# A change to a kernel

A Trainium2 kernel in raw Bass. Each change is traced through the code before it is run; then its result is given, and at the end why.

## The inputs

The reference program's inputs, by name, type and shape:

~~~text
x: float32 [16, 64, 128]
ctx_768: float32 [16, 64, 96]
L0_attn_Wq: float32 [128, 128]
L0_attn_bq: float32 [128]
L0_attn_Wk: float32 [128, 128]
L0_attn_bk: float32 [128]
L0_attn_Wv: float32 [128, 128]
L0_attn_bv: float32 [128]
L0_attn_Wo: float32 [128, 128]
L0_attn_bo: float32 [128]
L0_xattn_Wq: float32 [128, 512]
L0_xattn_Wk: float32 [96, 512]
L0_xattn_Wv: float32 [96, 512]
L0_xattn_Wo: float32 [512, 128]
L0_xattn_bo: float32 [128]
L0_ffn_gate_w: float32 [128, 8]
L0_ffn_exp_gate: float32 [8, 128, 176]
L0_ffn_exp_up: float32 [8, 128, 176]
L0_ffn_exp_down: float32 [8, 176, 128]
L0_ffn_sh_gate: float32 [2, 128, 176]
L0_ffn_sh_up: float32 [2, 128, 176]
L0_ffn_sh_down: float32 [2, 176, 128]
~~~

## The kernel

This version passes the check below. Parts that the changes do not touch are left out, as marked.

~~~python
from contextlib import ExitStack
import numpy as np
import concourse.bass as bass
from concourse import mybir
P = 128
B, S, D = 16, 64, 128
T = B * S
NT = T // P
HALF = T // 2
TPH = NT // 2
BPH = B // 2
H1, D1 = 16, 8
G, HG = 4, 4
H2, D2 = 8, 64
HP = H2 // 2
DC = 96
E, F, NSH = 8, 176, 2
FT = (E + NSH) * F
KT = -(-FT // P)
RT = E * F // P
assert RT * P == E * F
EPS = 1e-5
SCALE1, SCALE2 = D1 ** -0.5, D2 ** -0.5
NU1, NU = 16, 24
BLK = 8
WLO = 32
ORDER = list(range(RT, KT)) + list(range(RT)) + list(range(RT)) + list(range(RT, KT))
MISC = (["ln1_0", "q_0", "k_0", "ln1_1", "q_1", "k_1", "v_0", "cv_0", "cv_1", "q_2", "k_2", "v_1",
# ... lines 29 to 33 left out
LN = ["ln1_0", "ln1_1", "ln2_0", "ln2_1", "ln3_0", "ln3_1"]
def decoder_layer(nc, x, ctxT, attn_w, attn_b, bias_rows, xw_q, xw_k, xw_v, xw_o, gate_w, w_gate, w_up,
                  w_down, consts, rope, selector, out):
    f32, f16, i32 = mybir.dt.float32, mybir.dt.float16, mybir.dt.int32
    ALU, ACT, AX = mybir.AluOpType, mybir.ActivationFunctionType, mybir.AxisListType
    ctx = ExitStack()
    with ctx:
        def sb(name, shape, dt=f32):
            return ctx.enter_context(nc.sbuf_tensor(name, shape, dt))
        def sem(name):
            return ctx.enter_context(nc.semaphore(name))
# ... lines 45 to 57 left out
        CH = H2 * D2
# ... lines 59 to 70 left out
        mask_h2 = consts_sb[:, D + HG:D + HG + 2]
        mask_g = consts_sb[:, D + HG + 2:D + HG + 2 + G]
        tri = consts_sb[:, D + HG + 2 + G:D + HG + 2 + G + E * E]
        ones_h = consts_sb[:, D + HG + 2 + G + E * E:].rearrange("p (a c) -> p a c", a=2)
        rope_sb = sb("rope_sb", [D, 2, S])
        sel_sb = sb("sel_sb", [P, RT * P], f16)
        QT = 4 * S
        t12 = sb("t12", [D, 2 * HALF])
        OT = t12
        qkr = sb("qkr", [D, 2 * HALF])
        qr, kr = (qkr[:, :].rearrange("p (r k t) -> p r k t", r=2, k=2)[:, :, i, :] for i in range(2))
        qG = sb("qG", [D, G, T])
        kM = sb("kM", [D, B, HG, S])
        VM = sb("VM", [P, 2, NT, G, 2, 32])
        kxM = sb("kxM", [P, HP, B, 2, S])
        Vx = sb("Vx", [P, B, HP, D2])
        qx = qG
        mx = sb("mx", [P, 2, BLK])
        NE = 4
# ... lines 90 to 92 left out
        rs = sb("rs", [P, NE, BLK])
        rsum = sb("rsum", [P, QT])
        NPT = 6
        PT = sb("PT", [P, NPT, BLK * S])
# ... lines 97 to 114 left out
        wT = sb("wT", [P, T], f16)
        ffn = qG[:, :, :].rearrange("p g t -> p (g t)").rearrange("p (n t) -> p n t", t=HALF)
        sg, hu, hh = ffn[:, 0:2, :], ffn[:, 2:4, :], ffn[:, 4:6, :]
        hs = ffn[:, 6:8, :].bitcast(f16).rearrange("p r (i t) -> p r i t", i=2)
        raw = qG[:, :, :].rearrange("p g t -> p (g t)")
        attn_raw, xwq_raw = raw[:, 0:5 * D], raw[:, 5 * D:5 * D + CH]
        yT = qkr[:, HALF:]
        y_sb = x2_sb
        bank = [ctx.enter_context(nc.psum_tensor(f"bank{i}", [P, 512], f32)) for i in range(8)]
        sbank = lambda u: bank[u % 3]
        tbank = lambda u: bank[3 + u % 2]
        kxbank = lambda i: bank[min(3 + i, 5)]
        pvb = bank[5]
        gbank = lambda u: bank[u % 2]
        ubank = lambda u: bank[2 + u % 2]
        wbank = bank[4]
        ld = {n: sem(f"ld_{n}") for n in ("x0", "x1", "ctx", "aw", "wo", "ab", "rows", "xq", "xk", "xv", "xo", "gw",
                                          "cst", "rope", "sel")}
        chunk_in = [sem(f"chunk_in{i}") for i in range(2)]
        chunk_hi = sem("chunk_hi")
        chunk_lo = sem("chunk_lo")
        aw_hi, aw_lo = sem("aw_hi"), sem("aw_lo")
        padded = sem("padded")
        zeroed = sem("zeroed")
        dve_c = sem("dve_c")
        pool_c = sem("pool_c")
        act_c = sem("act_c")
        misc_full = [sem(f"misc_full{i}") for i in range(2)]
        misc_free = [sem(f"misc_free{i}") for i in range(2)]
        gw_split = sem("gw_split")
        kx_full, kx_free = sem("kx_full"), sem("kx_free")
        xn_ready = sem("xn_ready")
        var_ready = sem("var_ready")
        rstd_ready = sem("rstd_ready")
        xnT_hi = sem("xnT_hi")
        rot_ready = sem("rot_ready")
        q_masked = sem("q_masked")
        k_masked = sem("k_masked")
        vm_ready = sem("vm_ready")
        s_full = sem("s_full")
        s_sub = sem("s_sub")
        e_ready = sem("e_ready")
        r_ready = sem("r_ready")
        p_ready = sem("p_ready")
        t_full = sem("t_full")
        t_copied = sem("t_copied")
        pv_full = sem("pv_full")
        pv_copied = sem("pv_copied")
        ot_ready = sem("ot_ready")
        cv_ready = sem("cv_ready")
        qx_ready = sem("qx_ready")
        xb_ready = sem("xb_ready")
        lsft_ready, lex_ready = sem("lsft_ready"), sem("lex_ready")
        wte_ready = sem("wte_ready")
        g_full, u_full, w_full = sem("g_full"), sem("u_full"), sem("w_full")
        sg_ready = sem("sg_ready")
        hu_ready = sem("hu_ready")
        h_ready = sem("h_ready")
        h_hi = sem("h_hi")
        h_lo = sem("h_lo")
        down_done = sem("down_done")
        yT_ready = sem("yT_ready")
        y_ready = sem("y_ready")
        stored = sem("stored")
        def misc(name):
            i = MISC.index(name)
            return i % 2, i // 2
        def misc_claim(pe, name):
            b, n = misc(name)
            if n:
                pe.wait_ge(misc_free[b], n)
            return bank[6 + b], misc_full[b]
        def misc_read(eng, name):
            b, n = misc(name)
            eng.wait_ge(misc_full[b], n + 1)
            return bank[6 + b], misc_free[b]
        def routed_before(u):
            return sum(k < RT for k in ORDER[:u])
        def rows(k):
            return min(P, FT - k * P)
        CHUNKS = []
# ... lines 196 to 201 left out
        CHUNK_AT = [3, 4, 5, 6, 10, 11, 12, 13, 14, 20, 21, 22, 23]
# ... lines 203 to 205 left out
        def landed(eng, c):
            eng.wait_ge(chunk_in[c % 2], 16 * (c // 2 + 1))
        block = ctx.enter_context(nc.Block())
        @block.sync
        def _(sp):
            def load(name, dst, src):
                sp.dma_start(dst, src).then_inc(ld[name], 16)
            def load_x(hf):
                sp.dma_start(x_sb[:, hf * TPH:(hf + 1) * TPH, :],
                             x[hf * HALF:(hf + 1) * HALF].rearrange("(n p) d -> p n d", p=P)).then_inc(ld[f"x{hf}"], 16)
# ... lines 216 to 221 left out
            load("xq", xwq_raw, xw_q)
            load("rows", rows_sb[:], bias_rows.unsqueeze(0).broadcast_to([P, 2, D]))
            load("wo", wo_sb[:], attn_w[:, 5, :])
            load("xo", xwo_sb[:], xw_o)
            load("gw", gate_raw[:], gate_w)
            load("sel", sel_sb[:], selector)
            for c, (src, _, r, cols) in enumerate(CHUNKS):
                if c >= 2:
                    sp.wait_ge(chunk_lo, c - 1)
                dst = stage[c % 2][0:r, 0:cols.stop - cols.start]
                if len(src.shape) == 3:
                    dst = dst.rearrange("p (k d) -> p k d", d=D)
                sp.dma_start(dst, src).then_inc(chunk_in[c % 2], 16)
            for hf in range(2):
                sp.wait_ge(y_ready, hf + 1)
                sp.dma_start(out[hf * HALF:(hf + 1) * HALF].rearrange("(n p) d -> p n d", p=P),
                             y_sb[:, hf * TPH:(hf + 1) * TPH, :]).then_inc(stored, 16)
            sp.wait_ge(stored, 32)
        @block.gpsimd
        def _(pool):
            def rest(dst, src, k):
                pool.wait_ge(aw_hi, k)
                nc.gpsimd.tensor_tensor(dst[1], src, dst[0], ALU.subtract).then_inc(aw_lo, 1)
            def inverse_std(k):
                pool.wait_ge(var_ready, k + 1)
                if k >= 2:
                    pool.wait_ge(xn_ready, k - 1)
                nc.gpsimd.tensor_scalar(ve[:, k % 2, :], mv[:, k % 2, :, 1], EPS, None, ALU.add).then_inc(pool_c, 1)
                pool.wait_ge(pool_c, k + 2)
                nc.gpsimd.tensor_tensor(rstd[:, k % 2, :], ve[:, k % 2, :], minus_half[:],
                                        ALU.pow).then_inc(rstd_ready, 1)
            def rotated(quad):
                for name in "qk":
                    b, n = misc(f"{name}_{quad}")
                    pool.wait_ge(misc_free[b], n + 1)
                pool.wait_ge(q_masked, G * (quad - 1))
                t = t12[:, :].rearrange("p (k i t) -> p k i t", k=2, i=2)
                nc.gpsimd.tensor_tensor(qkr[:, quad % 2 * HALF:(quad % 2 + 1) * HALF].rearrange(
                    "p (k t) -> p k t", k=2), t[:, :, 0, :], t[:, :, 1, :], ALU.add).then_inc(rot_ready, 1)
            def mask_k(quad):
                pool.wait_ge(rot_ready, quad + 1)
                nc.gpsimd.tensor_tensor(
                    kM[:, 4 * quad:4 * quad + 4],
                    kr[:, quad % 2, :].rearrange("p (b t) -> p b t", t=S).unsqueeze(2).broadcast_to([D, 4, HG, S]),
                    mask_h4.unsqueeze(1).unsqueeze(3).broadcast_to([D, 4, HG, S]), ALU.mult).then_inc(k_masked, 1)
            def split_chunk(c):
                _, dst, r, cols = CHUNKS[c]
                pool.wait_ge(chunk_hi, c + 1)
                nc.gpsimd.tensor_tensor(dst[0:r, 1, cols], stage[c % 2][0:r, 0:cols.stop - cols.start],
                                        dst[0:r, 0, cols], ALU.subtract).then_inc(chunk_lo, 1)
            def split_h(u):
                r = rows(ORDER[u])
                pool.wait_ge(h_hi, u + 1)
                nc.gpsimd.tensor_tensor(hs[0:r, u % 2, 1, :], hh[0:r, u % 2, :], hs[0:r, u % 2, 0, :],
                                        ALU.subtract).then_inc(h_lo, 1)
            def divide(u):
                pool.wait_ge(r_ready, u - NU1 + 1)
                v = ex[:, u % NE, :].rearrange("p (c t) -> p c t", t=S)
                nc.gpsimd.tensor_tensor(v, v, rs[:, u % NE, :].unsqueeze(2).broadcast_to([P, BLK, S]),
                                        ALU.mult).then_inc(p_ready, 1)
            def x2_bias(hf):
                b, n = misc(f"wo_{hf}")
                pool.wait_ge(misc_free[b], n + 1)
                tl = slice(hf * TPH, (hf + 1) * TPH)
                nc.gpsimd.tensor_tensor(x2b_sb[:, tl, :], x2_sb[:, tl, :],
                                        rows_sb[:, 1:2, :].broadcast_to([P, TPH, D]), ALU.add).then_inc(xb_ready, 1)
            nc.gpsimd.memset(minus_half[:], -0.5).then_inc(pool_c, 1)
            pool.wait_ge(pool_c, 1)
            inverse_std(0)
            rest([attn_w_sb[:, i].rearrange("p k d -> p (k d)") for i in range(2)], attn_raw, 1)
            inverse_std(1)
            rest([xwq_sb[:, i] for i in range(2)], xwq_raw, 2)
            nc.gpsimd.memset(VM[:], 0.0).then_inc(zeroed, 1)
            nc.gpsimd.memset(wT[:], 0.0).then_inc(zeroed, 1)
            pool.wait_ge(ld["rows"], 16)
            pool.wait_ge(xn_ready, 2)
            nc.gpsimd.tensor_tensor(xb_sb[:], x_sb[:], rows_sb[:, 0:1, :].broadcast_to([P, NT, D]),
                                    ALU.add).then_inc(xb_ready, 1)
            nc.gpsimd.memset(PTx[:], 0.0).then_inc(zeroed, 1)
            rotated(2)
            mask_k(2)
            for c in range(3):
                split_chunk(c)
            rotated(3)
            mask_k(3)
            for c in range(3, 8):
                split_chunk(c)
            inverse_std(2)
            split_chunk(8)
            x2_bias(0)
            for u in range(NU1, NU):
                divide(u)
                if u == 17:
                    inverse_std(3)
                if u == 19:
                    x2_bias(1)
                if u == 23:
                    inverse_std(4)
                if 20 <= u <= 23:
                    split_chunk(u - 11)
            for u in range(2 * KT - 2):
                split_h(u)
                if u == 0:
                    inverse_std(5)
        @block.scalar
        def _(act):
            def copy_kx(i):
                hp, hf = i % HP, i // HP
                if hf == 0:
                    act.wait_ge(kx_full, i + 1)
                    ps, free = kxbank(i), kx_free
                else:
                    ps, free = misc_read(act, f"kx_{i}")
                if i == 0:
                    act.wait_ge(ld["cst"], 16)
                src = ps[:, :].rearrange("p (b t) -> p b t", t=S)
                for j in range(2):
                    ins = nc.scalar.activation(kxM[:, hp, hf * BPH:(hf + 1) * BPH, j, :], src, ACT.Copy,
                                               scale=mask_h2[:, j:j + 1])
                ins.then_inc(free, 1)
            def split_weights(dst, src, name):
                act.wait_ge(ld[name], 16)
                nc.scalar.copy(dst, src).then_inc(aw_hi, 1)
            def chunk_float16(c):
                _, dst, r, cols = CHUNKS[c]
                landed(act, c)
                nc.scalar.copy(dst[0:r, 0, cols], stage[c % 2][0:r, 0:cols.stop - cols.start]).then_inc(chunk_hi, 1)
            def copy_xnT(stage, hf):
                ps, _ = misc_read(act, f"ln{stage}_{hf}")
                nc.scalar.copy(xnT[:, 0, hf * HALF:(hf + 1) * HALF], ps[:, :]).then_inc(xnT_hi, 1)
            def copy_v(hf):
                if hf == 0:
                    act.wait_ge(zeroed, 1)
                ps, free = misc_read(act, f"v_{hf}")
                for b2 in range(2):
                    for h2 in range(2):
                        src = ps[b2 * S:(b2 + 1) * S, :].rearrange("p (n a h d) -> p n a h d", a=2, h=2, d=D1)[:, :, :, h2, :]
                        dst = VM[h2 * S:(h2 + 1) * S, b2, hf * TPH:(hf + 1) * TPH].rearrange(
                            "p n g a c -> p (n g) a c")
                        for a in range(2):
                            col = (2 * a + h2) * D1
                            ins = nc.scalar.copy(dst[:, :, a, col:col + D1], src[:, :, a, :])
                ins.then_inc(free, 1)
            def mask_q(quad):
                act.wait_ge(rot_ready, quad + 1)
                if quad == 0:
                    act.wait_ge(aw_lo, 2)
                for g in range(G):
                    nc.scalar.activation(qG[:, g, quad * QT:(quad + 1) * QT], qr[:, quad % 2, :], ACT.Copy,
                                         scale=mask_g[:, g:g + 1]).then_inc(q_masked, 1)
            def exponentials(u):
                act.wait_ge(s_sub, u + 1)
                if u >= NE:
                    act.wait_ge(t_full, u - NE + 1)
                nc.scalar.activation(ex[:, u % NE, :], sh[:, u % 2, :], ACT.Exp,
                                     scale=SCALE1 if u < NU1 else SCALE2).then_inc(e_ready, 1)
            def copy_t(u):
                act.wait_ge(t_full, u + 1)
                if u < NU1:
                    if u >= NPT:
                        act.wait_ge(pv_full, (u - NPT) // 4 + 1)
                    nc.scalar.copy(PT[:, u % NPT, :], tbank(u)[:, :]).then_inc(t_copied, 1)
                else:
                    if u == NU1:
                        act.wait_ge(zeroed, 3)
                    if u >= NU1 + 2:
                        act.wait_ge(pv_full, 4 + u - 2 - NU1 + 1)
                    src = tbank(u)[:, :].rearrange("p (c s) -> p c s", s=S)
                    for j in range(2):
                        r = slice(j * S, (j + 1) * S)
                        ins = nc.scalar.copy(PTx[r, u % 2, :, j, :], src[r])
                    ins.then_inc(t_copied, 1)
            def copy_cv(p):
                ps, free = misc_read(act, f"cv_{p}")
                for b2 in range(2):
                    for h2 in range(2):
                        src = ps[b2 * S:(b2 + 1) * S, :].rearrange("p (n h d) -> p n h d", h=2, d=D2)[:, :, h2, :]
                        ins = nc.scalar.copy(Vx[h2 * S:(h2 + 1) * S, 2 * p + b2, :, :], src)
                ins.then_inc(free, 1)
            def bias_ot(quad):
                act.wait_ge(pv_copied, quad + 1)
                o = OT[:, quad * QT:(quad + 1) * QT]
                nc.scalar.activation(o, o, ACT.Identity, bias=attn_b_sb[:, 4:5]).then_inc(ot_ready, 1)
            def copy_xq(hf):
                act.wait_ge(s_full, NU1 if hf else NU1 // 2)
                for hp in range(HP):
                    ps, free = misc_read(act, f"xq_{hf}_{hp}")
                    nc.scalar.copy(qx[:, hp, hf * HALF:(hf + 1) * HALF], ps[:, :]).then_inc(free, 1)
            def copy_otx(p):
                act.wait_ge(pv_full, 4 + p + 1)
                if p >= 2:
                    b, n = misc(f"xwo_{p - 2}")
                    act.wait_ge(misc_full[b], n + 1)
                nc.scalar.copy(OTx[:, p % 2, :, :].rearrange("p k s -> p (k s)"), pvb[:, :]).then_inc(pv_copied, 1)
            def router_exp(hf):
                act.wait_ge(lsft_ready, hf + 1)
                if hf:
                    act.wait_ge(wte_ready, hf)
                nc.scalar.activation(lex[:], lsft[:], ACT.Exp).then_inc(lex_ready, 1)
            def silu(u):
                r = rows(ORDER[u])
                act.wait_ge(g_full, u + 1)
                if u >= 2:
                    act.wait_ge(hu_ready, u - 1)
                nc.scalar.activation(sg[0:r, u % 2, :], gbank(u)[0:r, :], ACT.Silu).then_inc(sg_ready, 1)
            def h_float16(u):
                r = rows(ORDER[u])
                act.wait_ge(h_ready, u + 1)
                if u >= 2:
                    act.wait_ge(down_done, u - 1)
                nc.scalar.copy(hs[0:r, u % 2, 0, :], hh[0:r, u % 2, :]).then_inc(h_hi, 1)
            def copy_yT(hf):
                act.wait_ge(down_done, KT * (hf + 1))
                if hf:
                    b, n = misc("y_0")
                    act.wait_ge(misc_full[b], n + 1)
                nc.scalar.copy(yT, pvb[:, :]).then_inc(yT_ready, 1)
            act.dma_start(ctxT_sb[0:DC, :], ctxT).then_inc(ld["ctx"], 16)
            act.dma_start(consts_sb[:], consts).then_inc(ld["cst"], 16)
            act.dma_start(attn_b_sb[:], attn_b).then_inc(ld["ab"], 16)
            split_weights(attn_w_sb[:, 0].rearrange("p k d -> p (k d)"), attn_raw, "aw")
            copy_xnT(1, 0)
            split_weights(xwq_sb[:, 0], xwq_raw, "xq")
            copy_kx(0)
            copy_kx(1)
            copy_xnT(1, 1)
            mask_q(0)
            copy_kx(2)
            for j in range(NU + 4):
                if j == 16:
                    copy_t(14)
                    copy_t(15)
                if j == 18:
                    copy_t(16)
                if j == 19:
                    copy_xnT(2, 1)
                if j < NU:
                    exponentials(j)
                if j == 17:
                    bias_ot(3)
                if j == 0:
                    copy_v(0)
                    mask_q(1)
                if j in (1, 2):
                    copy_cv(j - 1)
                if j in (9, 12):
                    bias_ot(j // 3 - 3)
                if j == 16:
                    bias_ot(2)
                if 2 <= j < NU + 2 and not 16 <= j <= 19:
                    copy_t(j - 2)
                if j == 4:
                    mask_q(2)
                if j == 3:
                    copy_kx(3)
                if j == 5:
                    copy_v(1)
                if j in (8, 11):
                    copy_cv((j - 2) // 3)
                if j == 9:
                    mask_q(3)
                if j == 14:
                    copy_xnT(2, 0)
                if j == 15:
                    copy_kx(4)
                    copy_xq(0)
                if j == 16:
                    copy_kx(5)
                if j == 17:
                    copy_kx(6)
                if j == 18:
                    copy_kx(7)
                if j == 19:
                    copy_t(17)
                if j == 25:
                    copy_xnT(3, 0)
                if j - 3 >= NU1 and j - 3 < NU:
                    copy_otx(j - 3 - NU1)
                if j == 19:
                    copy_cv(4)
                    copy_cv(5)
                    copy_xq(1)
                    copy_cv(6)
                if j == 20:
                    copy_cv(7)
                if j == 27:
                    router_exp(0)
                if j in CHUNK_AT:
                    chunk_float16(CHUNK_AT.index(j))
# ... lines 511 to 523 left out
        def _(dve):
            chain = [0]
            def link(ins):
                chain[0] += 1
                ins.then_inc(dve_c, 1)
                dve.wait_ge(dve_c, chain[0])
            def statistics(k, src):
                hf = k % 2
                for n in range(TPH):
                    ins = nc.vector.bn_stats(st[:, n, :], src[:, hf * TPH + n, :])
                link(ins)
                for n in range(TPH):
                    ins = nc.vector.bn_aggr(mv[:, hf, n, :], st[:, n, :])
                ins.then_inc(var_ready, 1)
                dve.wait_ge(var_ready, k + 1)
            def normalise(k, src):
                hf = k % 2
                dve.wait_ge(rstd_ready, k + 1)
                if k >= 2:
                    b, n = misc(LN[k - 2])
                    dve.wait_ge(misc_full[b], n + 1)
                for n in range(TPH):
                    ins = nc.vector.tensor_scalar(xn_sb[:, hf, n, :], src[:, hf * TPH + n, :], mv[:, hf, n, 0:1],
                                                  rstd[:, hf, n:n + 1], ALU.subtract, ALU.mult)
                ins.then_inc(xn_ready, 1)
            def rest_xnT(k):
                tok = slice(k % 2 * HALF, (k % 2 + 1) * HALF)
                ps, free = misc_read(dve, LN[k])
                dve.wait_ge(xnT_hi, k + 1)
                nc.vector.tensor_tensor(xnT[:, 1, tok], ps[:, :], xnT[:, 0, tok], ALU.subtract).then_inc(free, 1)
            def rotate(quad, names="qk"):
                if quad == 0:
                    dve.wait_ge(ld["rope"], 16)
                    dve.wait_ge(ld["ab"], 16)
                if quad >= 1:
                    dve.wait_ge(rot_ready, quad)
                for k, name in ((0, "q"), (1, "k")):
                    if name not in names:
                        continue
                    ps, free = misc_read(dve, f"{name}_{quad}")
                    for i in range(2):
                        ins = nc.vector.scalar_tensor_tensor(
                            t12[:, (2 * k + i) * QT:(2 * k + i + 1) * QT].rearrange("p (b s) -> p b s", s=S),
                            ps[:, i * QT:(i + 1) * QT].rearrange("p (b s) -> p b s", s=S),
                            attn_b_sb[:, 2 * k + i:2 * k + i + 1],
                            rope_sb[:, i:i + 1, :].broadcast_to([D, 4, S]), ALU.add, ALU.mult)
                    ins.then_inc(free, 1)
                if quad >= 2:
                    return
                for name in "qk":
                    b, n = misc(f"{name}_{quad}")
                    dve.wait_ge(misc_free[b], n + 1)
                t = t12[:, :].rearrange("p (k i t) -> p k i t", k=2, i=2)
                nc.vector.tensor_tensor(qkr[:, quad % 2 * HALF:(quad % 2 + 1) * HALF].rearrange(
                    "p (k t) -> p k t", k=2), t[:, :, 0, :], t[:, :, 1, :], ALU.add).then_inc(rot_ready, 1)
                dve.wait_ge(rot_ready, quad + 1)
            def mask_k(quad):
                if quad == 0:
                    dve.wait_ge(ld["cst"], 16)
                for i in range(HG):
                    ins = nc.vector.tensor_scalar(kM[:, 4 * quad:4 * quad + 4, i, :],
                                                  kr[:, quad % 2, :].rearrange("p (b t) -> p b t", t=S),
                                                  mask_h4[:, i:i + 1], None, ALU.mult)
                ins.then_inc(k_masked, 1)
                dve.wait_ge(k_masked, quad + 1)
            def shift(u):
                dve.wait_ge(s_full, u + 1)
                v = sbank(u)[:, :].rearrange("p (c t) -> p c t", t=S)
                link(nc.vector.reduce_max(mx[:, u % 2, :], v, AX.X))
                if u >= 2:
                    dve.wait_ge(e_ready, u - 1)
                nc.vector.tensor_tensor(sh[:, u % 2, :].rearrange("p (c t) -> p c t", t=S), v,
                                        mx[:, u % 2, :].unsqueeze(2).broadcast_to([P, BLK, S]),
                                        ALU.subtract).then_inc(s_sub, 1)
            def sums(u):
                dve.wait_ge(e_ready, u + 1)
                if u >= NU1 + NE:
                    dve.wait_ge(p_ready, u - NU1 - NE + 1)
                link(nc.vector.reduce_sum(ls[:, u % NE, :], ex[:, u % NE, :].rearrange("p (c t) -> p c t", t=S), AX.X))
                nc.vector.reciprocal(rs[:, u % NE, :], ls[:, u % NE, :]).then_inc(r_ready, 1)
            def divide_ot(quad):
                dve.wait_ge(pv_full, quad + 1)
                link(nc.vector.reciprocal(rsum[:], pvb[:, QT:2 * QT]))
                if quad == 0:
                    dve.wait_ge(rot_ready, 4)
                nc.vector.tensor_tensor(OT[:, quad * QT:(quad + 1) * QT], pvb[:, 0:QT], rsum[:],
                                        ALU.mult).then_inc(pv_copied, 1)
                dve.wait_ge(pv_copied, quad + 1)
            def add_x2(hf):
                dve.wait_ge(xb_ready, 1)
                ps, free = misc_read(dve, f"wo_{hf}")
                tl = slice(hf * TPH, (hf + 1) * TPH)
                nc.vector.tensor_tensor(x2_sb[:, tl, :].rearrange("p n d -> p (n d)"), ps[:, :],
                                        xb_sb[:, tl, :].rearrange("p n d -> p (n d)"), ALU.add).then_inc(free, 1)
                b, n = misc(f"wo_{hf}")
                dve.wait_ge(misc_free[b], n + 1)
            def add_x3(p):
                if p in (0, TPH):
                    dve.wait_ge(xb_ready, 2 + p // TPH)
                ps, free = misc_read(dve, f"xwo_{p}")
                nc.vector.tensor_tensor(x3_sb[:, p, :], ps[:, 0:D], x2b_sb[:, p, :], ALU.add).then_inc(free, 1)
                if p % TPH == TPH - 1:
                    b, n = misc(f"xwo_{p}")
                    dve.wait_ge(misc_free[b], n + 1)
                    b, n = misc(f"xwo_{p - 1}")
                    dve.wait_ge(misc_free[b], n + 1)
            def route_shift(hf):
                ps, free = misc_read(dve, f"gate_{hf}")
                link(nc.vector.tensor_copy(lg[:].rearrange("p n e -> p (n e)"), ps[:, 0:TPH * E]))
                nc.vector.reduce_max(lm[:], ps[:, 0:TPH * E].rearrange("p (n e) -> p n e", e=E), AX.X).then_inc(free, 1)
                b, n = misc(f"gate_{hf}")
                dve.wait_ge(misc_free[b], n + 1)
                if hf:
                    dve.wait_ge(lex_ready, hf)
                nc.vector.tensor_tensor(lsft[:], lg[:], lm[:].unsqueeze(2).broadcast_to([P, TPH, E]),
                                        ALU.subtract).then_inc(lsft_ready, 1)
            def route_compare():
                other = lg[:].unsqueeze(2).broadcast_to([P, TPH, E, E])
                own = lg[:].unsqueeze(3).broadcast_to([P, TPH, E, E])
                nc.vector.tensor_tensor(gt, other, own, ALU.is_gt)
                link(nc.vector.tensor_tensor(eq, other, own, ALU.is_equal))
            def route_rank():
                eqf = eq.rearrange("p n e f -> p n (e f)")
                link(nc.vector.tensor_tensor(eqf, eqf, tri.unsqueeze(1).broadcast_to([P, TPH, E * E]), ALU.mult))
                link(nc.vector.tensor_tensor(gt, gt, eq, ALU.add))
                link(nc.vector.reduce_sum(rank[:], gt, AX.X))
            def route_weights(hf):
                dve.wait_ge(lex_ready, hf + 1)
                link(nc.vector.scalar_tensor_tensor(wk[:], rank[:], 1.5, lex[:], ALU.is_lt, ALU.mult))
                link(nc.vector.reduce_sum(wsum[:], wk[:], AX.X))
                link(nc.vector.reciprocal(wrec[:], wsum[:]))
                if hf:
                    b, n = misc("wt_0")
                    dve.wait_ge(misc_full[b], n + 1)
                nc.vector.tensor_tensor(wte[:], wk[:], wrec[:].unsqueeze(2).broadcast_to([P, TPH, E]),
                                        ALU.mult).then_inc(wte_ready, 1)
                dve.wait_ge(wte_ready, hf + 1)
            def split_wT(hf):
                if hf == 0:
                    dve.wait_ge(zeroed, 2)
                ps, free = misc_read(dve, f"wt_{hf}")
                tok = slice(hf * HALF, (hf + 1) * HALF)
                link(nc.vector.tensor_copy(wT[0:E, tok], ps[0:E, :]))
                nc.vector.tensor_tensor(wT[WLO:WLO + E, tok], ps[0:E, :], wT[0:E, tok], ALU.subtract).then_inc(free, 1)
                b, n = misc(f"wt_{hf}")
                dve.wait_ge(misc_free[b], n + 1)
            def hidden(u):
# ... lines 671 to 676 left out
                routed = k < RT
                dst = hu[0:r, u % 2, :] if routed else hh[0:r, u % 2, :]
                nc.vector.tensor_tensor(dst, ubank(u)[0:r, :], sg[0:r, u % 2, :], ALU.mult).then_inc(hu_ready, 1)
                dve.wait_ge(hu_ready, u + 1)
                if routed:
                    dve.wait_ge(w_full, routed_before(u) + 1)
                    nc.vector.tensor_tensor(hh[:, u % 2, :], wbank[:, :], hu[:, u % 2, :], ALU.mult).then_inc(h_ready, 1)
                else:
                    dve.sem_inc(h_ready, 1)
            def rest_h(u):
                r = rows(ORDER[u])
                dve.wait_ge(h_hi, u + 1)
                dve.wait_ge(h_lo, u)
                nc.vector.tensor_tensor(hs[0:r, u % 2, 1, :], hh[0:r, u % 2, :], hs[0:r, u % 2, 0, :],
                                        ALU.subtract).then_inc(h_lo, 1)
            def add_y(hf):
                ps, free = misc_read(dve, f"y_{hf}")
                tl = slice(hf * TPH, (hf + 1) * TPH)
                nc.vector.tensor_tensor(y_sb[:, tl, :].rearrange("p n d -> p (n d)"), ps[:, :],
                                        x3_sb[:, tl, :].rearrange("p n d -> p (n d)"), ALU.add).then_inc(y_ready, 1)
            for t in (ctxT_sb, xwk_sb, xwv_sb):
                nc.vector.memset(t[DC:P, :], 0.0).then_inc(padded, 1)
            dve.wait_ge(ld["x0"], 16)
            statistics(0, x_sb)
            normalise(0, x_sb)
            dve.wait_ge(ld["x1"], 16)
            statistics(1, x_sb)
            rest_xnT(0)
            normalise(1, x_sb)
            rotate(0)
            mask_k(0)
            rest_xnT(1)
            for j in range(NU + 4):
                if j < NU:
                    shift(j)
                if j == 17:
                    divide_ot(3)
                if NU1 < j < NU and j not in (18, 20):
                    sums(j - 1)
                if j == NU - 1:
                    sums(j)
                if j == 17:
                    sums(17)
                    add_x2(1)
                    statistics(3, x2_sb)
                if j == 1:
                    rotate(1)
                    mask_k(1)
                if j == 2:
                    rotate(2, "q")
                if j == 3:
                    rotate(2, "k")
                if j == 8:
                    rotate(3, "q")
                    rotate(3, "k")
                if j == 10:
                    dve.wait_ge(ld["gw"], 16)
                    nc.vector.tensor_copy(gate_sb[:, 0, :], gate_raw[:]).then_inc(gw_split, 1)
                    dve.wait_ge(gw_split, 1)
                    nc.vector.tensor_tensor(gate_sb[:, 1, :], gate_raw[:], gate_sb[:, 0, :],
                                            ALU.subtract).then_inc(gw_split, 1)
                if j == 9:
                    divide_ot(0)
                if j == 12:
                    divide_ot(1)
                if j == 14:
                    add_x2(0)
                    statistics(2, x2_sb)
                if j == 15:
                    normalise(2, x2_sb)
                    rest_xnT(2)
                    divide_ot(2)
                if j == 18:
                    normalise(3, x2_sb)
                if j == 19:
                    rest_xnT(3)
                    sums(19)
                if 0 <= j - 4 - NU1 < NT:
                    add_x3(j - 4 - NU1)
                if j == 23:
                    statistics(4, x3_sb)
                if j == 24:
                    normalise(4, x3_sb)
# ... lines 760 to 793 left out
        def _(pe):
            mm = nc.tensor.matmul
            claimed = [0]
            def claim(name):
                assert MISC[claimed[0]] == name, (MISC[claimed[0]], name)
                claimed[0] += 1
                return misc_claim(pe, name)
            def mm3(ps, w, x, start=True, stop=True):
                mm(ps, w[0], x[0], start=start, stop=False)
                mm(ps, w[0], x[1], start=False, stop=False)
                return mm(ps, w[1], x[0], start=False, stop=stop)
            def tokens(a, b):
                return xnT[:, 0, a:b], xnT[:, 1, a:b]
            def context_keys(i):
# ... lines 808 to 812 left out
                if hf == 0:
                    if i == 3:
                        pe.wait_ge(kx_free, 3)
                    ps, full = kxbank(i), kx_full
                else:
                    ps, full = claim(f"kx_{i}")
                mm(ps[:, :], xwk_sb[:, hp * P:(hp + 1) * P], ctxT_sb[:, hf * HALF:(hf + 1) * HALF],
                   start=True, stop=True).then_inc(full, 1)
            def transpose_xn(stage, hf):
                ps, full = claim(f"ln{stage}_{hf}")
                if stage == 1 and hf == 0:
                    pe.wait_ge(ld["cst"], 16)
                pe.wait_ge(xn_ready, 2 * (stage - 1) + hf + 1)
                for n in range(TPH):
                    ins = nc.tensor.transpose(ps[:, n * P:(n + 1) * P], xn_sb[:, hf, n, :], ident)
                ins.then_inc(full, 1)
            def xnT_wait(stage, hf):
                b, n = misc(f"ln{stage}_{hf}")
                pe.wait_ge(misc_free[b], n + 1)
            def queries_keys(quad):
                if quad == 0:
                    pe.wait_ge(aw_lo, 1)
                xnT_wait(1, quad // 2)
                for k, name in enumerate("qk"):
                    ps, full = claim(f"{name}_{quad}")
                    for i in range(2):
                        ins = mm3(ps[:, i * QT:(i + 1) * QT], [attn_w_sb[:, s, 2 * k + i, :] for s in range(2)],
                                  tokens(quad * QT, (quad + 1) * QT))
                    ins.then_inc(full, 1)
            def values(hf):
                xnT_wait(1, hf)
                ps, full = claim(f"v_{hf}")
                for n in range(TPH):
                    t = (hf * TPH + n) * P
                    ins = mm3(ps[:, n * P:(n + 1) * P], tokens(t, t + P), [attn_w_sb[:, s, 4, :] for s in range(2)])
                ins.then_inc(full, 1)
            def context_values(p):
                ps, full = claim(f"cv_{p}")
                if p == 0:
                    pe.wait_ge(ld["xv"], 16)
                mm(ps[:, :], ctxT_sb[:, p * P:(p + 1) * P], xwv_sb[:, :], start=True, stop=True).then_inc(full, 1)
            def scores(u):
                if u >= 3:
                    pe.wait_ge(s_sub, u - 2)
                if u < NU1:
                    quad, g = u // 4, u % 4
                    pe.wait_ge(q_masked, u + 1)
                    if g == 0:
                        pe.wait_ge(k_masked, quad + 1)
                    for pp in range(2):
                        for b2 in range(2):
                            b = 4 * quad + 2 * pp + b2
                            ins = mm(sbank(u)[b2 * S:(b2 + 1) * S, pp * HG * S:(pp + 1) * HG * S],
                                     qG[:, g, b * S:(b + 1) * S], kM[:, b].rearrange("p i t -> p (i t)"),
                                     start=True, stop=True)
                else:
                    p = u - NU1
                    if p % TPH == 0:
                        for hp in range(HP - 2, HP):
                            b, n = misc(f"xq_{p // TPH}_{hp}")
                            pe.wait_ge(misc_free[b], n + 1)
                    if p == TPH:
                        for i in (2 * HP - 2, 2 * HP - 1):
                            b, n = misc(f"kx_{i}")
                            pe.wait_ge(misc_free[b], n + 1)
                    for hp in range(HP):
                        for b2 in range(2):
                            b = 2 * p + b2
                            ins = mm(sbank(u)[b2 * S:(b2 + 1) * S, hp * P:(hp + 1) * P],
                                     qx[:, hp, b * S:(b + 1) * S], kxM[:, hp, b].rearrange("p j t -> p (j t)"),
                                     start=True, stop=True)
                ins.then_inc(s_full, 1)
            def transpose_p(u):
                if u < NU1:
                    pe.wait_ge(e_ready, u + 1)
                else:
                    pe.wait_ge(p_ready, u - NU1 + 1)
                if u < 2:
                    pe.wait_ge(kx_free, u + 1)
                if u >= 2:
                    pe.wait_ge(t_copied, u - 1)
                for c in range(4):
                    ins = nc.tensor.transpose(tbank(u)[:, c * P:(c + 1) * P], ex[:, u % NE, c * P:(c + 1) * P], ident)
                ins.then_inc(t_full, 1)
            def attend(quad):
# ... lines 898 to 901 left out
                if quad == 0:
                    pe.wait_ge(kx_free, HP)
                else:
                    pe.wait_ge(pv_copied, quad)
                for pp in range(2):
                    for b2 in range(2):
                        tile = 2 * quad + pp
                        col = (2 * pp + b2) * S
                        for what in range(2):
                            for a in range(2):
                                for g in range(G):
                                    ptg = PT[:, (4 * quad + g) % NPT, :].rearrange("p (c s) -> p c s", s=S)
                                    ins = mm(pvb[32 * g:32 * (g + 1), what * QT + col:what * QT + col + S],
                                             ones_h[:, a, :] if what else VM[:, b2, tile, g, a, :],
                                             ptg[:, (2 * pp + a) * 2 + b2, :], start=(a == 0), stop=(a == 1),
                                             skip_group_check=True)
                ins.then_inc(pv_full, 1)
            def project_o(hf):
                ps, full = claim(f"wo_{hf}")
                pe.wait_ge(ot_ready, 2 * hf + 2)
                if hf == 0:
                    pe.wait_ge(ld["wo"], 16)
                for n in range(TPH):
                    t = (hf * TPH + n) * P
                    ins = mm(ps[:, n * P:(n + 1) * P], OT[:, t:t + P], wo_sb[:, :], start=True, stop=True)
                ins.then_inc(full, 1)
            def cross_queries(hf):
                if hf == 0:
                    pe.wait_ge(aw_lo, 2)
                xnT_wait(2, hf)
                for hp in range(HP):
                    ps, full = claim(f"xq_{hf}_{hp}")
                    mm3(ps[:, :], [xwq_sb[:, s, hp * P:(hp + 1) * P] for s in range(2)],
                        tokens(hf * HALF, (hf + 1) * HALF)).then_inc(full, 1)
# ... lines 936 to 949 left out
            def cross_project(p):
                if p == 0:
                    pe.wait_ge(ld["xo"], 16)
                ps, full = claim(f"xwo_{p}")
                pe.wait_ge(pv_copied, 4 + p + 1)
                for k in range(HP):
                    ins = mm(ps[:, 0:D], OTx[:, p % 2, k, :], xwo_sb[:, k, :], start=(k == 0), stop=(k == HP - 1))
                ins.then_inc(full, 1)
            def gate(hf):
                ps, full = claim(f"gate_{hf}")
                if hf == 0:
                    pe.wait_ge(gw_split, 2)
                xnT_wait(3, hf)
                for n in range(TPH):
                    t = (hf * TPH + n) * P
                    ins = mm3(ps[:, n * E:(n + 1) * E], tokens(t, t + P), [gate_sb[:, s, :] for s in range(2)])
                ins.then_inc(full, 1)
            def transpose_w(hf):
                ps, full = claim(f"wt_{hf}")
                pe.wait_ge(wte_ready, hf + 1)
                for n in range(TPH):
                    ins = nc.tensor.transpose(ps[0:E, n * P:(n + 1) * P], wte[:, n, :], ident)
                ins.then_inc(full, 1)
# ... lines 973 to 988 left out
            def spread_w(u):
                hf, k = u // KT, ORDER[u]
                if k >= RT:
                    return
                if routed_before(u) == hf * RT:
                    b, n = misc(f"wt_{hf}")
                    pe.wait_ge(misc_free[b], n + 1)
                    if hf == 0:
                        pe.wait_ge(ld["sel"], 16)
                pe.wait_ge(h_ready, u)
                mm(wbank[:, :], sel_sb[:, k * P:(k + 1) * P], wT[:, hf * HALF:(hf + 1) * HALF],
                   start=True, stop=True).then_inc(w_full, 1)
            def expert_down(u):
                hf, k = u // KT, ORDER[u]
                r = rows(k)
                if u == 0:
                    pe.wait_ge(pv_copied, 4 + NT)
                if u == KT:
                    pe.wait_ge(yT_ready, 1)
                pe.wait_ge(h_lo, u + 1)
                mm3(pvb[:, :], [wd_sb[0:r, s, k * D:(k + 1) * D] for s in range(2)],
                    [hs[0:r, u % 2, s, :] for s in range(2)], start=(u % KT == 0),
                    stop=(u % KT == KT - 1)).then_inc(down_done, 1)
            def transpose_y(hf):
                ps, full = claim(f"y_{hf}")
                pe.wait_ge(yT_ready, hf + 1)
                for n in range(TPH):
                    ins = nc.tensor.transpose(ps[:, n * P:(n + 1) * P], yT[:, n * P:(n + 1) * P], ident)
                ins.then_inc(full, 1)
            context_keys(0)
            transpose_xn(1, 0)
            context_keys(1)
            queries_keys(0)
            transpose_xn(1, 1)
            context_keys(2)
            scores(0)
            scores(1)
            queries_keys(1)
            scores(2)
            context_keys(3)
            values(0)
            context_values(0)
            context_values(1)
            scores(3)
            queries_keys(2)
            for i in range(NU):
                transpose_p(i)
                if i + 4 < NU and not 12 <= i <= 19:
                    scores(i + 4)
                if i == 2:
                    values(1)
                if i in (6, 9):
                    context_values(i // 3)
                if i == 4:
                    queries_keys(3)
                if i in (5, 8, 12):
                    attend((5, 8, 12).index(i))
                if i == 10:
                    project_o(0)
                if i == 12:
                    transpose_xn(2, 0)
                if i == 13:
                    context_keys(4)
                if i == 14:
                    cross_queries(0)
                if i == 15:
                    context_keys(5)
                    scores(16)
                    scores(17)
                    attend(3)
                    scores(18)
                    context_keys(6)
                    project_o(1)
                    scores(19)
                    context_keys(7)
                if i == 17:
                    transpose_xn(2, 1)
                if i - 1 >= NU1:
# ... lines 1067 to 1104 left out
def _tables():
# ... lines 1106 to 1109 left out
    mask_h2 = (row[:, None] // S == np.arange(2)).astype(f)
    mask_g = (row[:, None] // (HG * D1) == np.arange(G)).astype(f)
    tri = np.broadcast_to((np.arange(E)[None, :] < np.arange(E)[:, None]).astype(f).reshape(1, E * E), (P, E * E))
    ones_h = np.concatenate([(np.arange(HG * D1)[None, :] // D1 == 2 * a + row[:, None] // S).astype(f)
                             for a in range(2)], axis=1)
    consts = np.concatenate([ident, mask_h4, mask_h2, mask_g, tri, ones_h], axis=1)
    inv_freq = (f(1.0) / f(10000.0) ** (np.arange(0, D1, 2, dtype=f) / f(D1))).astype(f)
    freqs = (np.arange(S, dtype=f)[None, :] * inv_freq[row % D1 % 4][:, None]).astype(f)
# ... lines 1118 to 1124 left out
def kernel(**inputs):
# ... lines 1126 to 1150 left out
    args = [nc.dram_tensor(k, v.shape, mybir.dt.from_np(v.dtype), kind="ExternalInput").ap()
            for k, v in arrays.items()]
    out = nc.dram_tensor("out_dram", (T, D), mybir.dt.float32, kind="ExternalOutput").ap()
# ... lines 1154 to 1157 left out
~~~

## The check

Each version is built for the chip and then run in the instruction-level simulator with its race detector on. The run must end, and the outputs must be finite and agree with the reference within bounds. A version can fail by a data race, a semaphore race, a deadlock, NaN or inf, wrong values, a read of memory that it has not written, or a refusal by the build. The simulator fills memory that was never written with NaN and refuses most reads of bytes that still belong to an earlier tile.

## Change 1, to the kernel above

~~~diff
--- before.py
+++ after.py
@@ -258,6 +258,11 @@
                 t = t12[:, :].rearrange("p (k i t) -> p k i t", k=2, i=2)
                 nc.gpsimd.tensor_tensor(qkr[:, quad % 2 * HALF:(quad % 2 + 1) * HALF].rearrange(
                     "p (k t) -> p k t", k=2), t[:, :, 0, :], t[:, :, 1, :], ALU.add).then_inc(rot_ready, 1)
+            def mask_q(quad):
+                pool.wait_ge(rot_ready, quad + 1)
+                nc.gpsimd.tensor_tensor(qG[:, :, quad * QT:(quad + 1) * QT],
+                                        qr[:, quad % 2, :].unsqueeze(1).broadcast_to([D, G, QT]),
+                                        mask_g.unsqueeze(2).broadcast_to([D, G, QT]), ALU.mult).then_inc(q_masked, G)
             def mask_k(quad):
                 pool.wait_ge(rot_ready, quad + 1)
                 nc.gpsimd.tensor_tensor(
@@ -298,11 +303,14 @@
             nc.gpsimd.tensor_tensor(xb_sb[:], x_sb[:], rows_sb[:, 0:1, :].broadcast_to([P, NT, D]),
                                     ALU.add).then_inc(xb_ready, 1)
             nc.gpsimd.memset(PTx[:], 0.0).then_inc(zeroed, 1)
+            mask_q(1)
             rotated(2)
+            mask_q(2)
             mask_k(2)
             for c in range(3):
                 split_chunk(c)
             rotated(3)
+            mask_q(3)
             mask_k(3)
             for c in range(3, 8):
                 split_chunk(c)
@@ -461,7 +469,6 @@
                     bias_ot(3)
                 if j == 0:
                     copy_v(0)
-                    mask_q(1)
                 if j in (1, 2):
                     copy_cv(j - 1)
                 if j in (9, 12):
@@ -470,16 +477,12 @@
                     bias_ot(2)
                 if 2 <= j < NU + 2 and not 16 <= j <= 19:
                     copy_t(j - 2)
-                if j == 4:
-                    mask_q(2)
                 if j == 3:
                     copy_kx(3)
-                if j == 5:
+                if j == 4:
                     copy_v(1)
-                if j in (8, 11):
-                    copy_cv((j - 2) // 3)
-                if j == 9:
-                    mask_q(3)
+                if j in (9, 12):
+                    copy_cv(j // 3 - 1)
                 if j == 14:
                     copy_xnT(2, 0)
                 if j == 15:
@@ -551,15 +554,13 @@
                 ps, free = misc_read(dve, LN[k])
                 dve.wait_ge(xnT_hi, k + 1)
                 nc.vector.tensor_tensor(xnT[:, 1, tok], ps[:, :], xnT[:, 0, tok], ALU.subtract).then_inc(free, 1)
-            def rotate(quad, names="qk"):
+            def rotate(quad):
                 if quad == 0:
                     dve.wait_ge(ld["rope"], 16)
                     dve.wait_ge(ld["ab"], 16)
                 if quad >= 1:
                     dve.wait_ge(rot_ready, quad)
-                for k, name in ((0, "q"), (1, "k")):
-                    if name not in names:
-                        continue
+                for k, name in enumerate("qk"):
                     ps, free = misc_read(dve, f"{name}_{quad}")
                     for i in range(2):
                         ins = nc.vector.scalar_tensor_tensor(
@@ -721,14 +722,12 @@
                     statistics(3, x2_sb)
                 if j == 1:
                     rotate(1)
+                if j == 2:
                     mask_k(1)
-                if j == 2:
-                    rotate(2, "q")
                 if j == 3:
-                    rotate(2, "k")
+                    rotate(2)
                 if j == 8:
-                    rotate(3, "q")
-                    rotate(3, "k")
+                    rotate(3)
                 if j == 10:
                     dve.wait_ge(ld["gw"], 16)
                     nc.vector.tensor_copy(gate_sb[:, 0, :], gate_raw[:]).then_inc(gw_split, 1)
@@ -1030,11 +1029,12 @@
             context_values(0)
             context_values(1)
             scores(3)
-            queries_keys(2)
             for i in range(NU):
                 transpose_p(i)
                 if i + 4 < NU and not 12 <= i <= 19:
                     scores(i + 4)
+                if i == 0:
+                    queries_keys(2)
                 if i == 2:
                     values(1)
                 if i in (6, 9):
~~~

### Trace

1. Hunks, in order.
- Pool `mask_q(quad)` is new: it reads `qr[:, quad % 2]` and `mask_g`, writes `qG[:, :, quad*QT:(quad+1)*QT]`, and adds `G` = 4 to `q_masked`.
- Pool body: `mask_q(1)` comes after the `PTx` memset, `mask_q(2)` after `rotated(2)`, `mask_q(3)` after `rotated(3)`.
- Act: `mask_q(1)`, `(2)` and `(3)` are removed; `copy_v(1)` moves from j=5 to j=4; `copy_cv(2)` and `(3)` move from j=8, 11 to j=9, 12.
- DVE: `rotate` loses `names`; `mask_k(1)` moves to j=2; `rotate(2)` is whole at j=3; `rotate(3)` is one call at j=8.
- PE: `queries_keys(2)` moves from before the loop to i=0, after `scores(4)`.

2. Operands of the new instruction. Output is [128, 4, 256]. `qr[:, quad % 2, :]` is [128, 256], broadcast to [128, 4, 256], and `mask_g` is [128, 4], broadcast likewise. All three lie in SBUF, so the rule that GpSimd cannot touch PSUM is kept. The Trainium skill's overview says compute semaphores increment by 1; here the amount is 4. Whether the builder takes that as a hard limit cannot be read from the code, so this stays a smaller doubt.

3. Does Pool see its inputs? `pool.wait_ge(rot_ready, quad + 1)` covers the rotated data. For quad 1 the add is on DVE; for 2 and 3 it is Pool's own `rotated`, and the wait also orders the cores. `mask_g` is in `consts_sb`: DVE's `mask_k(0)` waited for `ld["cst"]` before the second `rot_ready`, so it has landed.

4. `qG` shares bytes with `attn_raw` and `xwq_raw`, columns 0 to 1151 of the flat row. Quad 1 writes 256:512 of g=0, inside `attn_raw`. Act's reads are over through `rest`'s waits on `aw_hi` 1 and 2. Pool's own `rest` read of `attn_raw` is proved by `rot_ready` 2: that `rest` raises `aw_lo`, which PE waits for in `queries_keys(0)`, and DVE reads q_0 and k_0 from there before it raises `rot_ready`. No overwrite there.

5. Claims and PE order. The printed `MISC` start is ln1_0, q_0, k_0, ln1_1, q_1, k_1, v_0, cv_0, cv_1, q_2, k_2, v_1. With `queries_keys(2)` at i=0 it still follows `context_values(1)` and precedes `values(1)` at i=2, so the claim assert holds. q_2 is index 9, bank 7, n=4: it needs cv_0 freed, which is `copy_cv(0)` at j=1. k_2 is index 10, bank 6, n=5, freed by cv_1 at j=2.

6. Can that deadlock? PE at i=0 has `scores(4)`, which needs `s_sub` 2, `q_masked` 5 and `k_masked` 2. `mask_k(1)` at DVE j=2 follows `shift(2)`, and `scores(2)` was issued before the loop. DVE j=3 needs `scores(3)`, also before the loop, then `rotate(2)` needs q_2 and k_2, available after `scores(4)`. Pool's `mask_q(1)` needs only `rot_ready` 2 and its preceding loads. No cycle. At i=2, `values(1)` needs q_2 free, from DVE j=3; act's `copy_v(1)` at j=4 needs `s_sub` 5, from DVE j=4. That advances too.

7. Later trips. `scores(8)` at i=4 needs `q_masked` 9, reached once `rotated(2)` and `mask_q(2)` run. `copy_cv(2)` at j=9 follows `context_values(2)` at i=6; `copy_cv(3)` at j=12 follows i=9, and `exponentials(12)` there needs `scores(12)`, issued at i=8. No printed wait runs ahead. The complete `MISC` list is partly left out, but the claim order after v_1 is not altered.

8. Now `q_masked`. Formerly only act incremented it, by 1, sixteen times, on one strict FIFO. Now act supplies the first four (`mask_q(0)`, g=0..3) and Pool adds 4 three times. The waits are `pe.wait_ge(q_masked, u + 1)` and Pool's `pool.wait_ge(q_masked, G * (quad - 1))`. Is Pool's first +4 ordered after act's fourth +1?

9. Follow Pool's chain backwards. `mask_q(1)` waits `rot_ready` 2. That comes from DVE `rotate(1)` at j=1, after `shift(0)` and `shift(1)`. `shift(1)` waits `s_full` 2, from `scores(1)`, which waits `q_masked` 2. So act's g=0 and g=1 are known done. `rotate(1)` also waits q_1 and k_1, from `queries_keys(1)`; PE issues that after `scores(1)` and before `scores(2)`. Its claims need ln1_0, k_0, q_0 and ln1_1 frees, all by DVE. Nothing here waits on act's g=2 or g=3.

10. Pool's other preceding waits: `aw_hi` 2 is raised before act's `mask_q(0)`; `xn_ready` 2 is DVE's; `ld["rows"]` is a DMA. None lies after g=3. Act's first later signal, `kx_free` for `copy_kx(2)`, is waited on in `context_keys(3)`, after `scores(2)` on PE, and not on Pool's chain. `exponentials` come later still, and neither `shift(0)` nor `shift(1)` waits `e_ready`.

11. Consequence with numbers. With act at 2, Pool may add 4 and make 6. `scores(2)`, waiting for 3, and `scores(3)`, waiting for 4, can then be met by Pool's increment although `qG[:, 2]` and `qG[:, 3]` of quad 0 are not written. The engines are independent processors, ordered only by semaphores. In the usual timing act is done long before, since Pool must wait through PE, DVE and its memsets, so the numbers would probably be right; but the wait's meaning is not fixed by any ordering.

12. Related exposure: `rotated(2)` waits `q_masked` 4, meant as quad 0's four reads of `qr` half 0. Counting Pool's own 4, it no longer proves act's last reads. Its q_2 and k_2 waits help: `queries_keys(2)` comes after `context_keys(3)` with `kx_free` 3, and now also after `transpose_p(0)` with `e_ready` 1, both later in act's queue. So this overwrite is closed by that path. Quads 1 to 3 are incremented by Pool alone in sequence.

13. Contrast with `k_masked`, shared by DVE and Pool: DVE's second increment is waited by `dve.wait_ge(k_masked, quad + 1)` before `rotate(2)`, which feeds Pool. `q_masked` has no such hand-over at its first change of engine.

14. Ranking. Memory, claims and progress hold in the printed lines. The unordered increments of `q_masked` by act (g=2, 3) and Pool (quad 1), against `scores(2)` and `scores(3)`, exist on every build and should be reported as a semaphore race; the stale read of `qG` would be only its possible consequence. The increment of 4 is a lesser risk of refusal. Forecast: a semaphore race on `q_masked`.

Verdict before the run: it fails with a semaphore race (chance of passing: 12 in 100).

### Result

The version failed with a semaphore race.

~~~text
SemaphoreRace: Pool (I-116) increments semaphore 138:q_masked from 4 to 8 and is not ordered after PE (I-1448)'s wait for it >= 3, which can be met by Activation (I-275) (incremented it to 3) and also by this update: on hardware the wait may pass after either.
~~~

## Trying a fix

Step 11 found it: PE's wait for `q_masked` >= 3 is `scores(2)`; Activation's increment to 3 and Pool's `mask_q(1)`, 4 to 8, can both meet it. Pool needs a wait for G * quad before each mask, ordering its increment after all earlier ones, including those for `scores(3)`.

~~~diff
--- before.py
+++ after.py
@@ -260,4 +260,5 @@
                     "p (k t) -> p k t", k=2), t[:, :, 0, :], t[:, :, 1, :], ALU.add).then_inc(rot_ready, 1)
             def mask_q(quad):
+                pool.wait_ge(q_masked, G * quad)
                 pool.wait_ge(rot_ready, quad + 1)
                 nc.gpsimd.tensor_tensor(qG[:, :, quad * QT:(quad + 1) * QT],
~~~

Pool's increment now follows the increments that every lower PE wait counts, so none can be met by the wrong mask. The waits ask for 4, 8 and 12; Activation supplies the first 4 from `mask_q(0)` before its loop, and Pool supplies the rest itself, so no cycle arises. The amount of 4 was already accepted by the run. The remaining risk is a second fault in the moved `rotate`, `copy_v` and `copy_cv` calls, whose left-out neighbours cannot be read. Chance of passing: 86 in 100.

The patched version passed the check.

The run confirms that the patched version passes the check; it was not run on a chip. The patch cures the fault. It gives up the overlap of Pool's `mask_q(1)` with the end of Activation's `mask_q(0)`. No run tested the waits for 8 and 12 alone. The forecast's "left-out neighbours" is false of the moved calls, whose neighbours are printed; part of `MISC` and of `attend` is left out.

## Why change 1 failed

Unless the waiting engine already knows the increments that the wait counted, a wait must not be satisfiable by an increment that is ordered neither after the wait nor after those increments. The message reports that Pool's increment is not ordered after the wait for 3; the printed code does not order it after Activation's third increment either. In the passing kernel Activation alone incremented `q_masked`. `scores(3)` cannot read an unwritten `qG[:, 3]`: PE first runs `context_keys(3)`, whose wait for `kx_free` 3 is met by `copy_kx(2)`, behind `mask_q(0)` in Activation's queue.

A chip would be exposed as well: the Trainium skill's architecture page has engines running in parallel, ordered only by semaphores, and calls unsynchronised access a real hazard; harm would need Activation to lag.

The trace in hindsight. The forecast was right, and by the real cause. Steps 8 to 11 decided it, and step 11's pair is the one reported. Step 11 is false where it lets `scores(3)` pass before `qG[:, 3]` is written, and step 14 where it names `scores(3)` beside `scores(2)`: PE issues `scores(3)` after `context_keys(3)`, and the `kx_free` 3 awaited there already proves all four of Activation's increments. Step 6 is false where it says `mask_q(1)` "needs only `rot_ready` 2 and its preceding loads": earlier on Pool stand `var_ready` 1 and 2, `aw_hi` 1 and 2, `pool_c` and `xn_ready` 2 as well; no cycle follows. Step 10's list omits `var_ready` and `pool_c`, which are raised by DVE and Pool. Step 2's doubt about adding 4 is settled for build and simulator, since the runs accepted it; a chip is not. Step 12's overwrite was closed by `kx_free` 3; in the patched version Pool's own wait for 4 in `mask_q(1)` proves Activation's reads directly.

To carry over. When part of a loop's work moves to another engine but both engines keep incrementing one counting semaphore, check that the newcomer's first increment is ordered after every wait for the other engine's lower counts, or after the increments those waits count, except where the waiting engine already knows these increments by another wait, as `scores(3)` does here through `kx_free` 3; for the other waits, a chain that proves only some of the increments they count is not enough.
